# A change to a kernel

A Trainium2 kernel in raw Bass. Each change is traced through the code before it is run; then its result is given, and at the end why.

## The inputs

From the reference program:

~~~python
kernel_name = 'mk_seq_postln_d1_jaxref_r4_17ef04'
~~~

The reference program's inputs, by name, type and shape:

~~~text
L0_attn_x: float32 [32, 512, 256]
L0_attn_Wk: float32 [256, 256]
L0_attn_Wv: float32 [256, 256]
L0_attn_Wr: float32 [256, 256]
L0_attn_Wo: float32 [256, 256]
L0_attn_spatial_decay: float32 [256]
L0_attn_spatial_first: float32 [256]
L0_attn_mix_k: float32 [256]
L0_attn_mix_v: float32 [256]
L0_attn_mix_r: float32 [256]
L0_ffn_attention_mask: float32 [4, 1, 1024, 1024]
L0_ffn_position_ids: int32 [4, 1024]
L0_ffn_router_w: float32 [256, 1]
L0_ffn_router_b: float32 [1]
L0_ffn_wq: float32 [256, 256]
L0_ffn_wk: float32 [256, 256]
L0_ffn_wv: float32 [256, 256]
L0_ffn_wo: float32 [256, 256]
L0_ffn_w1: float32 [256, 1024]
L0_ffn_w2: float32 [1024, 256]
L0_ffn_ln1: float32 [256]
L0_ffn_ln2: float32 [256]
~~~

## The kernel

This version passes the check below. Parts that the changes do not touch are left out, as marked.

~~~python
import concourse.bass as bass
from concourse import mybir
from contextlib import ExitStack
import numpy as np
def rwkv_then_selected_block_kernel(nc, x_chan, w_attn, columns, mask_rows, positions,
                                    router_w, router_b, w_qk, w_v, w_o, w_up, w_down,
                                    out):
    fp32 = mybir.dt.float32
    i32 = mybir.dt.int32
    u32 = mybir.dt.uint32
    ALU = mybir.AluOpType
    ACT = mybir.ActivationFunctionType
    AX = mybir.AxisListType
    P = 128
    B, C, T = x_chan.shape
    CC = C // P
    TJ = T // P
    HALF = C // 4
    EPS = 1e-5
    RING = 4
    DEN_EXP = 32
    LN2 = 0.6931471805599453
    K = T // 8
    KC = K - 1
    NP = B // 2
    H, HD = 16, 16
    F = w_up.shape[1]
    FC = F // P
    GP = 2
    NG = NP // GP
    MASK_ACT = 13
    SEQS = ((0, 16), (16, 28), (28, 32))
    SA = 16
    S = 1024
    MB = positions.shape[1] // TJ
    TWO_PI_INV = 0.15915494309189535
    C1, C2, C3 = 6.28125, 0.0019340515136718750, 1.2556659146474e-06
    PI = 3.1415925
    HALF_PI = 1.5707963267948966
    MAGIC = 12582912.0
    NEG = -3.0e38
    ctx = ExitStack()
    with ctx:
        def sb(name, shape, dt=fp32):
            return ctx.enter_context(nc.sbuf_tensor(name, shape, dt))
        def sem(name):
            return ctx.enter_context(nc.semaphore(name))
# ... lines 48 to 64 left out
        MEAN, VAR, DOT, VE, VN, S1, S2 = range(7)
        stats_all = sb("stats_all", [P, B, TJ, 7])
        weights = sb("weights", [P, TJ, B])
        meansq = sb("meansq", [P, B, TJ])
        tokval = sb("tokval", [P, B, TJ, 4])
        ptok = sb("ptok", [P, MB * TJ], i32)
        kept = sb("kept", [P, 4, C])
        ARENA = 27520
        arena = sb("arena", [P, ARENA])
        top = [0]
        def place(*shape):
            n = 1
            for s in shape:
                n *= s
            a = arena[:, top[0]:top[0] + n]
            top[0] += n
            assert top[0] <= ARENA, top[0]
            if len(shape) == 2:
                a = a.rearrange("p (a b) -> p a b", b=shape[1])
            elif len(shape) == 3:
                a = a.rearrange("p (a b c) -> p a b c", b=shape[1], c=shape[2])
            return a
        def both(*shape):
            return [place(*shape), place(*shape)]
        xt = [place(TJ, C) for _ in range(RING)]
        st6 = both(TJ, 6)
        stat = both(TJ, 7)
        nm = both(TJ)
        xc = [place(CC, T) for _ in range(RING)]
        MIXED = top[0]
        xm = both(3, T)
        ek = place(CC, T)
        er = both(CC, T)
        aa = place(CC, T)
        bb = place(CC, T)
        num = both(CC, T)
        den = both(CC, T)
        ld = both(CC, T)
        gg = both(CC, T)
        LAST = 5 * T
        assert top[0] <= ARENA - LAST
        top[0] = ARENA - LAST
        diff = place(T)
        xs = [place(T) for _ in range(RING)]
        flat = den[0].rearrange("p a b -> p (a b)")
        NT = MB * TJ * HD // 2
        ang = flat[:, 0:NT]
        trn = flat[:, NT:3 * NT].rearrange("p (a n) -> p a n", a=2)
        trt = flat[:, 3 * NT:5 * NT].rearrange("p (a n) -> p a n", a=2)
        ps = ctx.enter_context(nc.psum_tensor("ps", [P, 8, 512], fp32))
        f32r = mybir.dt.float32r
        OHS = NP * TJ * P
        halves = sb("halves", [P, 14336], f32r)
        oh = halves[:, 0:OHS].rearrange("p (n j k) -> p n j k", j=TJ, k=P)
        oh32 = oh.bitcast(fp32)
        tok_halves = halves[:, OHS:OHS + B * TJ * 8].rearrange("p (b j a) -> p b j a", j=TJ, a=8)
        trig_halves = halves[:, OHS + B * TJ * 8:OHS + B * TJ * 8 + MB * TJ * 32].rearrange("p (t a) -> p t a", a=32)
        def half_at(at, a, b):
            return halves[:, at:at + a * b].rearrange("p (a b) -> p a b", b=b)
# ... lines 124 to 141 left out
        slot_of = sb("slot_of", [P, TJ, SA])
        pcol_i = sb("pcol_i", [P, 1], i32)
        pcol = sb("pcol", [P, 2])
        hind = sb("hind", [P, 2])
        seq_i = sb("seq_i", [P, NP], i32)
        seq = sb("seq", [P, NP])
        rowb = sb("rowb", [P, NP])
        mskb = sb("mskb", [P, NP])
        slot_i = sb("slot_i", [P, K], i32)
        slot_no = sb("slot_no", [P, K])
        thr = sb("thr", [P, NP])
        sel = sb("sel", [P, 2, NP])
        rowf = sb("rowf", [P, 2, NP])
        row_i = sb("row_i", [P, NP], i32)
        msk_i = sb("msk_i", [P, NP], i32)
        slot_halves = sb("slot_halves", [P, NP, 8])
        slotval = sb("slotval", [P, NP, 4])
        inv = sb("inv", [P, HD // 2])
        trig_part = sb("trig_part", [P, 4, 2 * HD])
        trg = sb("trg", [P, 2, NP, HD // 2])
        blk = sb("blk", [P, P // HD])
        bm = sb("bm", [P, 2])
        tcol = sb("tcol", [P, TJ])
        norm2 = [sb("norm2_0", [P, 3]), sb("norm2_1", [P, 3])]
        fst = sb("fst", [P, 2, GP, 10])
        dtick = sb("dtick", [P, 1])
        top[0] = 0
        h2T = place(CC, NP * P)
        x1 = place(NP, C)
        top[0] = MIXED
        hn = both(C)
        hnT = both(CC, P)
        rq = both(2 * C)
        rtmp = place(2 * C)
        qT = both(CC, P)
        mall = place(NP, K)
        mrt = place(TJ, P)
        x_later = place(NP - 4, C)
        mx = both(H)
        rd = both(H)
        squares = place(C)
        osb = both(C)
        oT = both(CC, P)
        hn2 = both(C)
        after_small = top[0]
        kblk = [place(CC, 2 * P) for _ in range(2)]
        sc = ewb.rearrange("p a (h k) -> p (a h) k", k=K)
        pT = both(H // 2, P)
        pr = both(H, K)
        mask_ring = [place(T) for _ in range(3)]
        VB = RING * H * 34
        assert top[0] <= ARENA - VB, top[0]
        top[0] = ARENA - VB
        vblk = [place(2, H // 2 * 34) for _ in range(RING)]
        top[0] = after_small
        uT = both(FC, GP * P)
        x2 = both(GP, C)
        share = both(GP, C)
        top[0] = MIXED
        outr = place(NP, C)
        w_stage = wa.rearrange("p a b c -> p (a b c)")
        def mrow(q):
            return wa[:, q, :, :].rearrange("p c o -> p (c o)") if q < 3 else mask_ring[q % 3]
# ... lines 205 to 250 left out
        nm_done = sem("nm_done")
# ... lines 252 to 276 left out
        x_made = sem("x_made")
# ... lines 278 to 307 left out
        x1_done = sem("x1_done")
# ... lines 309 to 340 left out
        def u_of(g):
            return u_halves[1 if g.n == NG - 1 else 0]
        def first_part_over(eng):
            for k in range(RING):
                eng.wait_ge(row_out[k], 16 * (B // RING))
        block = ctx.enter_context(nc.Block())
        DEPTH = 3
        LOOPED = 4
        def periods(eng, period):
            for k in range(RING):
                period(At(0, k))
            with eng.Fori(1, LOOPED) as i:
                for k in range(RING):
                    period(At(i, k))
        def last_periods(period, first=LOOPED * RING, past=B + DEPTH):
            for n in range(first, past):
                period(At(n // RING, n % RING))
        PICK = 16
        def mask_bank(q):
            return 0 if q < 2 else 7
# ... lines 361 to 366 left out
        def pair(n):
            return At(n // RING, n % RING)
        class At:
# ... lines 370 to 373 left out
            def back(self, d):
                return At(self.i, self.k - d, self.ring)
            def exists(self):
                return not isinstance(self.n, int) or 0 <= self.n < B
            def below(self, count):
# ... lines 379 to 381 left out
            def had(self, d):
                return not isinstance(self.n, int) or self.n >= d
# ... lines 384 to 387 left out
        def _(sp):
# ... lines 389 to 404 left out
            def period(at):
                if at.back(-2).exists():
                    load_channels(at.back(-2))
                if at.had(3) and at.back(3).exists():
                    store_rows(at.back(3))
            sp.dma_start(ptok[:, :], positions).then_inc(pos_in, 16)
# ... lines 411 to 427 left out
        def _(pool):
# ... lines 429 to 478 left out
            def gather_rows(q, batch):
                pool.wait_ge(idx_ready, batch)
                past = SEQS[group_of(q)][1]
                for k in range(RING):
                    pool.wait_ge(row_out[k], 16 * len(range(k, past, RING)))
                g.indirect_dma_start(xsel(q), None, out_rows[0:past * T, :],
                                     bass.IndirectOffsetOnAxis(ap=row_i[:, q:q + 1], axis=0)).then_inc(rows_in[q % 8], 16)
            def gather_mask(q):
                if q >= 6:
                    pool.wait_ge(mt_turned, q - 2)
                g.indirect_dma_start(mrow(q), None, mask_rows,
                                     bass.IndirectOffsetOnAxis(ap=msk_i[:, q:q + 1], axis=0)).then_inc(mrow_in[q % 3], 16)
            def normed(q):
                pool.wait_ge(rows_in[q % 8], 16 * (q // 8 + 1))
                if q >= 2:
                    pool.wait_ge(hn_turned, q - 1)
                g.tensor_scalar(hn[q % 2], xsel(q), slotval[:, q, 2:3], None, ALU.mult).then_inc(hn_made, 1)
            def x_of(q):
                pool.wait_ge(hn_made, q + 1)
                g.tensor_scalar(xsel(q), xsel(q), slotval[:, q, 0:1], None, ALU.mult).then_inc(x_made, 1)
# ... lines 499 to 518 left out
            def split_weight(n):
                hi, lo = ((wup_hi, wup_lo), (wdn_hi, wdn_lo))[n // 4]
                part = slice(512 * (n % 4), 512 * (n % 4 + 1))
                pool.wait_ge(w_rounded, n // 2 + 1)
                g.tensor_tensor(lo.rearrange("p c o -> p (c o)")[:, part], w_stage[:, part], hi.rearrange("p c o -> p (c o)")[:, part].bitcast(fp32),
                                ALU.subtract).then_inc(w_split, 1)
            def period(at):
                nxt = at.back(-1)
                if nxt.exists():
                    differences_of(nxt)
                if isinstance(at.n, int) and at.n == B - 1:
                    attention_begun()
                if at.had(1) and at.back(1).exists():
                    gate_of(at.back(1))
                if nxt.exists():
                    mixes_of(nxt)
                if isinstance(at.n, int) and at.n == B - 1:
                    value_tiles_cleared()
                if at.exists():
                    log_sum_of(at)
                if at.had(2) and at.back(2).exists():
                    scale_of(at.back(2))
                if not isinstance(at.n, int):
# ... lines 542 to 544 left out
                        gather_rows(q, 1)
                if at.n == 30:
                    gather_rows(3, 2)
            def attention_begun():
                pool.wait_ge(r_ready, B - 1)
                for q in range(2):
                    normed(q)
                    x_of(q)
                pool.wait_ge(k_ready, B)
                gather_mask(0)
            periods(pool, period)
            last_periods(period, past=B)
            pool.wait_ge(r_ready, B)
            gather_mask(1)
            gate_of(At(0, B - 1))
            gather_mask(2)
            def scores_padded():
                pool.wait_ge(y_ready, B)
                for par in range(2):
                    g.memset(pr[par][:, :, KC:K], 0.0).then_inc(zeros_made, 1)
            for q in range(NP + 4):
                if 4 <= q:
                    normed2(q - 4)
                if q < NP:
                    rope_end(q)
                if q == 12:
                    for late in range(14, NP):
                        gather_rows(late, 6)
                if q + 2 < NP:
                    normed(q + 2)
                    x_of(q + 2)
                if q == 0:
                    scale_of(At(0, B - 2))
                    scores_padded()
                if q == 1:
                    scale_of(At(0, B - 1))
                    gather_rows(4, 2)
                    gather_rows(5, 2)
                if q == 3:
                    gather_rows(6, 3)
                    gather_rows(7, 3)
                if q == 5:
                    for late in range(8, 11):
                        gather_rows(late, 4)
                if q == 7:
                    for late in range(11, 14):
                        gather_rows(late, 5)
                if q + 3 < 14:
                    gather_mask(q + 3)
                if q == 12:
                    for late in range(14, NP):
                        gather_mask(late)
                if q in (11, 12, 16, 17):
                    for n in range(2):
                        split_weight({11: 0, 12: 2, 16: 4, 17: 6}[q] + n)
            def store(q):
                pool.wait_ge(outr_ready, q + 1)
                g.indirect_dma_start(out_rows, bass.IndirectOffsetOnAxis(ap=row_i[:, q:q + 1], axis=0),
                                     outr[:, q, :], None).then_inc(scattered, 16)
            for group in range(NG - 1):
                pool.wait_ge(x2_var_ready, GP * (group + 1))
                g.tensor_tensor(fst[:, group % 2, :, 9], fst[:, group % 2, :, 8], mhalf[:, 0:GP], ALU.pow).then_inc(x2_pow_done, GP)
                for q in range(GP * group, GP * group + GP):
                    store(q)
            for i in range(GP):
                q = NP - GP + i
                pool.wait_ge(x2_var_ready, q + 1)
                g.tensor_tensor(fst[:, (NG - 1) % 2, i, 9:10], fst[:, (NG - 1) % 2, i, 8:9], mhalf[:, 0:1], ALU.pow).then_inc(x2_pow_done, 1)
                store(q)
            pool.wait_ge(scattered, 16 * NP)
        @block.tensor
        def _(pe):
            mm = nc.tensor.matmul
            def keep_warm(bank, count):
                for _ in range(count):
                    mm(ps[:, bank, 0:P], ident[:, :], ident[:, :], start=True, stop=True)
            def projections(s):
                pe.wait_ge(mixed, s.n + 1)
                if isinstance(s.n, int) and s.n == 1:
                    pe.wait_ge(w1_split, 1)
                for m, bank, ready, used in ((0, psK, k_ready, den_done), (1, psV, v_ready, num_done), (2, psR, r_ready, clamp_done)):
                    if s.had(1):
                        pe.wait_ge(used, s.n)
                    if m == 2 and isinstance(s.n, int):
                        selection_read(s.n)
                    for o in range(CC):
                        out_part = slice(o * P, (o + 1) * P)
                        mm(bank[:, o, :], wa[:, m, 0, out_part], xm[s.par][:, m, :], start=True, stop=False)
                        if isinstance(s.n, int) and s.n == 0:
                            last = mm(bank[:, o, :], wa[:, m, 1, out_part], xc[s.k][:, 1, :], start=False, stop=True)
                            continue
# ... lines 636 to 650 left out
            def period(at):
                if at.exists():
                    projections(at)
                if at.had(1) and at.back(1).exists():
                    outputs(at.back(1))
                if isinstance(at.n, int):
# ... lines 657 to 686 left out
            def selection(n):
                if n == 19 or 27 <= n <= 30:
                    pe.wait_ge(clamp_done, n + 1)
                if n == 19:
                    weights_turn(0)
                if n == 27:
                    slots_turn(0, 5, 0)
                if 28 <= n <= 29:
                    picks(3 * (n - 28), 3 * (n - 28) + 3, 4, 0)
                if n == 30:
                    weights_turn(1)
# ... lines 698 to 711 left out
            def mask_turn(at):
                pe.wait_ge(mrow_in[at.n % 3], 16 * (at.n // 3 + 1))
                if at.n < 2:
                    pe.wait_ge(num_done, B)
                if at.had(1):
                    pe.wait_ge(mt_copied, at.n)
                if at.had(3):
                    pe.wait_ge(sub_done, at.n - 2)
                for j in range(TJ):
                    last = nc.tensor.transpose(ps[:, 2 + j // 2, 256 + j % 2 * P:256 + (j % 2 + 1) * P],
                                               mrow(at.n)[:, j * P:(j + 1) * P], ident[:, :])
                last.then_inc(mt_turned, 1)
            def mask_pick(at):
                pe.wait_ge(mt_copied, at.n + 1)
                if at.had(1):
                    pe.wait_ge(mall_done, at.n)
                if at.n >= 2:
                    pe.wait_ge(rope_part, at.n)
                for j in range(TJ):
                    last = mm(ps[:, mask_bank(at.n), 384:512], mrt[:, j, :], oh32[:, at.n, j, :], start=(j == 0), stop=(j == TJ - 1))
                last.then_inc(mask_picked, 1)
            def project_qk(at):
                pe.wait_ge(hnT_done, at.n + 1)
                if at.had(1):
                    pe.wait_ge(mall_done, at.n + 1)
                    pe.wait_ge(rope_part, at.n)
                if at.n >= 5:
                    pe.wait_ge(h2T_done, at.n - 4)
                if at.n == 1:
                    pe.wait_ge(y_read, B)
                for c in range(CC):
                    last = mm(ps[:, qk_bank(at.n), :], hnT[at.par][:, c, :], wqk[:, c, :], start=(c == 0), stop=(c == CC - 1))
                last.then_inc(qk_ready, 1)
            def project_v(at):
                if at.had(3):
                    pe.wait_ge(o_done, at.n - 2)
                for c in range(CC):
                    last = mm(ps[:, 4, 0:C], hnT[at.par][:, c, :], wv[:, c, :], start=(c == 0), stop=(c == CC - 1))
                last.then_inc(v_projected, 1)
# ... lines 751 to 757 left out
            def o_turn(at):
                pe.wait_ge(o_done, at.n + 1)
                selection_b_read(at.n + 3)
                if at.had(1):
                    pe.wait_ge(x1_done, at.n)
                for c in range(CC):
                    last = nc.tensor.transpose(ps[:, 6, c * P:(c + 1) * P], osb[at.par][:, c * P:(c + 1) * P], ident[:, :])
                last.then_inc(o_turned, 1)
            def hn_turn(at):
                pe.wait_ge(hn_made, at.n + 1)
                if at.had(1):
                    pe.wait_ge(hnT_done, at.n)
                if at.had(2):
                    pe.wait_ge(qT_done, at.n - 1)
                    pe.wait_ge(kblk_done, at.n - 1)
                for c in range(CC):
                    last = nc.tensor.transpose(ps[:, 5, c * P:(c + 1) * P], hn[at.par][:, c * P:(c + 1) * P], ident[:, :])
                last.then_inc(hn_turned, 1)
# ... lines 776 to 795 left out
            def values(at, v_before):
                pe.wait_ge(pT_done, at.n + 1)
                pe.wait_ge(vblk_done, v_before)
                for b in range(2):
                    for hp in range(H // 2):
                        last = mm(ps[b * K:(b + 1) * K, 4, hp * 34:(hp + 1) * 34], pT[at.par][:, hp % 4 * CC + hp // 4, b * K:(b + 1) * K],
                                  vblk[at.k][:, b, hp * 34:(hp + 1) * 34], start=True, stop=True)
                last.then_inc(pv_ready, 1)
# ... lines 804 to 828 left out
                if n == 10:
                    slots_turn(2, 6, 256)
                if n == 11:
                    picks(14, NP, 6, 256)
            def selection_b_read(n):
                if n == 3:
                    pe.wait_ge(values_kept, 3)
                if n == 4:
                    pe.wait_ge(slots_copied, 2)
                    pe.wait_ge(w_copied, 3)
                if n == 5:
                    pe.wait_ge(values_kept, 4)
                if n == 7:
                    pe.wait_ge(values_kept, 5)
                if n == 11:
                    pe.wait_ge(slots_copied, 3)
                if n == 12:
                    pe.wait_ge(values_kept, 6)
            def att_period(n):
                at = pair(n)
                if n + 1 < NP:
                    mask_turn(pair(n + 1))
                project_qk(at)
                if 2 <= n:
                    p_turn(pair(n - 2))
                project_v(at)
                if 3 <= n:
                    o_turn(pair(n - 3))
                scores(pair(n - 1))
                if n + 1 < NP:
                    hn_turn(pair(n + 1))
                    mask_pick(pair(n + 1))
                if 2 <= n:
                    values(pair(n - 2), n + 1)
                if 4 <= n:
                    hn2_turn(pair(n - 4), n + 1)
                qk_turn(at, min(n + 2, NP))
                if 3 <= n:
                    project_o(pair(n - 3))
                if n == 2:
                    selection_b(n)
            def closing_period(n):
                if n < NP + 2:
                    p_turn(pair(n - 2))
                if n < NP + 3:
                    o_turn(pair(n - 3))
                pe.wait_ge(qT_done, NP)
                pe.wait_ge(kblk_done, NP)
                keep_warm(5, 10)
                if n == NP:
                    scores(pair(n - 1))
                hn2_turn(pair(n - 4), NP)
                if n < NP + 2:
                    values(pair(n - 2), NP)
                pe.wait_ge(h2T_done, n - 3)
                if n == NP + 2:
                    up(At(0, 0, 2), 2, 4)
                if n < NP + 3:
                    project_o(pair(n - 3))
                if n == NP + 1:
                    pe.wait_ge(w_split, 4)
                    pe.wait_ge(pT_done, NP)
                    up(At(0, 0, 2), 0, 2)
            pe.wait_ge(w2_in, 3 * 16)
            pe.wait_ge(clamp_done, B)
            pe.wait_ge(den_done, B)
            hn_turn(pair(0))
            mask_turn(pair(0))
            project_qk(pair(0))
            project_v(pair(0))
            hn_turn(pair(1))
            mask_pick(pair(0))
            outputs(At(0, B - 1))
            qk_turn(pair(0), 2)
            mask_turn(pair(1))
            mask_pick(pair(1))
            def up(g, first=0, past=FC // 2):
                pe.wait_ge(h2_split, g.n + 1)
                for k in range(first, past):
                    if g.had(1):
                        pe.wait_ge(gelu_done, FC // 2 * (g.n - 1) + k + 1)
                    for h in range(2):
                        chunk = slice((2 * k + h) * P, (2 * k + h + 1) * P)
                        for c in range(CC):
                            for t, (w, x) in enumerate(((wup_hi, h2_hi), (wup_hi, h2_lo), (wup_lo, h2_hi))):
                                last = mm(ps[:, k, h * GP * P:(h + 1) * GP * P], w[:, c, chunk], x[g.par][:, c, :],
                                          start=(c == 0 and t == 0), stop=(c == CC - 1 and t == 2))
                    last.then_inc(up_ready, 1)
            def down(g):
                pe.wait_ge(u_split, g.n + 1)
                u_hi, u_lo = u_of(g)
                if g.had(2):
                    pe.wait_ge(x2_read, GP * (g.n - 1))
                for i in range(GP):
                    for f in range(FC):
                        for t, (x, w) in enumerate(((u_hi, wdn_hi), (u_hi, wdn_lo), (u_lo, wdn_hi))):
                            last = mm(ps[:, 4 + 2 * g.par + i, 0:C], x[:, f, i * P:(i + 1) * P], w[:, f, :],
                                      start=(f == 0 and t == 0), stop=(f == FC - 1 and t == 2))
                    last.then_inc(down_ready, 1)
            def mlp_period(g):
# ... lines 929 to 938 left out
        def _(act):
# ... lines 940 to 975 left out
            def evacuation_of(s):
# ... lines 977 to 979 left out
                a.activation(xt[s.k][:, :, :], psY[:, :, :], ACT.Copy).then_inc(y_read, 1)
            def variances_of(s):
                act.wait_ge(aggr_done, s.n + 1)
                a.activation(stat[s.par][:, :, VE], stat[s.par][:, :, VAR], ACT.Copy, bias=EPS)
                a.activation(stat[s.par][:, :, VN], stat[s.par][:, :, VAR], ACT.Copy, scale=1.0 + EPS / 4, bias=EPS * EPS / 4)
                a.activation(stat[s.par][:, :, MEAN], stat[s.par][:, :, MEAN], ACT.Copy, scale=-1.0).then_inc(t2_done, 1)
            def logs_of(s):
                act.wait_ge(t2_done, s.n + 1)
                if s.had(2):
                    act.wait_ge(rows_done, s.n - 1)
                a.activation(stat[s.par][:, :, S1:S2 + 1], stat[s.par][:, :, VE:VN + 1], ACT.Ln).then_inc(logs_done, 1)
            def roots_of(s):
                act.wait_ge(logs_done, s.n + 1)
                a.activation(stat[s.par][:, :, S1:S2 + 1], stat[s.par][:, :, S1:S2 + 1], ACT.Exp, scale=-0.5).then_inc(s2_done, 1)
            def rows_of(s):
                act.wait_ge(nm_done, s.n + 1)
                for j in range(TJ):
                    last = a.activation(xt[s.k][:, j, :], xt[s.k][:, j, :], ACT.Identity,
                                        scale=stat[s.par][:, j, S2:S2 + 1], bias=nm[s.par][:, j:j + 1])
                last.then_inc(rows_done, 1)
# ... lines 1000 to 1005 left out
            def hnT_copy(at):
                act.wait_ge(hn_turned, at.n + 1)
                if at.had(2):
                    act.wait_ge(v_projected, at.n - 1)
                for c in range(CC):
                    last = a.activation(hnT[at.par][:, c, :], ps[:, 5, c * P:(c + 1) * P], ACT.Copy, scale=gains[:, 0, c:c + 1])
                last.then_inc(hnT_done, 1)
            def period(at):
                if at.exists():
                    exp_k_of(at)
                if at.had(1) and at.back(1).exists():
                    reciprocal_of(at.back(1))
                if at.back(-1).exists():
                    differences_scaled(at.back(-1))
                if at.had(2) and at.back(2).exists():
                    variances_of(at.back(2))
                if at.exists():
                    exp_r_of(at)
                if at.had(2) and at.back(2).exists():
                    logs_of(at.back(2))
                if at.exists():
                    ln_den_of(at)
                if at.had(2) and at.back(2).exists():
                    roots_of(at.back(2))
                if at.exists():
                    ln_gate_of(at)
                if isinstance(at.n, int) and at.n == B - 1:
                    hnT_copy(pair(0))
                if at.had(1) and at.back(1).exists():
                    evacuation_of(at.back(1))
                if at.had(3) and at.back(3).exists() and not (isinstance(at.n, int) and at.n == B - 1):
                    rows_of(at.back(3))
                if isinstance(at.n, int) and at.n in (19, 30):
                    rms_of({19: 0, 30: 1}[at.n])
            def v_copy(at):
                act.wait_ge(v_projected, at.n + 1)
                if at.had(RING):
                    act.wait_ge(pv_ready, at.n - RING + 1)
                for b in range(2):
                    for h in range(2):
                        dst = vblk[at.k][h * K:(h + 1) * K, b, :].rearrange("p (n d) -> p n d", d=34)[:, :, h * HD:(h + 1) * HD]
                        src = ps[b * K:(b + 1) * K, 4, 0:C].rearrange("p (n d) -> p n d", d=2 * HD)[:, :, h * HD:(h + 1) * HD]
                        last = a.activation(dst, src, ACT.Copy)
                last.then_inc(vblk_done, 1)
# ... lines 1050 to 1056 left out
            def q_copy(at):
                act.wait_ge(qk_turned, at.n + 1)
                if at.had(2):
                    act.wait_ge(scores_ready, at.n - 1)
                a.activation(qT[at.par].rearrange("p c k -> p (c k)"), ps[:, 5, 0:CC * P], ACT.Copy).then_inc(qT_done, 1)
            def k_copy(at):
                for h in range(2):
                    last = a.activation(kblk[at.par][:, :, h * P:(h + 1) * P], ps[:, 5, CC * P:2 * CC * P].rearrange("p (c k) -> p c k", c=CC),
                                        ACT.Copy, scale=bm[:, h:h + 1])
                last.then_inc(kblk_done, 1)
            def pT_copy(at):
                act.wait_ge(p_turned, at.n + 1)
                if at.had(2):
                    act.wait_ge(pv_ready, at.n - 1)
                a.activation(pT[at.par].rearrange("p n k -> p (n k)"), ps[:, 0:2, :].rearrange("p b k -> p (b k)"), ACT.Copy).then_inc(pT_done, 1)
            def oT_copy(at):
                act.wait_ge(o_turned, at.n + 1)
                a.activation(oT[at.par].rearrange("p c k -> p (c k)"), ps[:, 6, 0:C], ACT.Copy).then_inc(oT_done, 1)
            def norm2_of(at):
                act.wait_ge(x1_done, at.n + 1)
                a.activation(squares, x1[:, at.n, :], ACT.Square, accum_out=norm2[at.par][:, 0:1]).then_inc(ssq2_done, 1)
                act.wait_ge(ssq2_done, at.n + 1)
                a.activation(norm2[at.par][:, 1:2], norm2[at.par][:, 0:1], ACT.Ln, scale=1.0 / C, bias=lnbias[:, 1:2]).then_inc(ln2_done, 1)
                act.wait_ge(ln2_done, at.n + 1)
                a.activation(norm2[at.par][:, 2:3], norm2[at.par][:, 1:2], ACT.Exp, scale=-0.5).then_inc(rstd2_done, 1)
            def weight_rounded(n):
                hi = (wup_hi, wdn_hi)[n // 2]
                part = slice(1024 * (n % 2), 1024 * (n % 2 + 1))
                act.wait_ge(w_staged, 16 * (n // 2 + 1))
                if n == 2:
                    act.wait_ge(mask_picked, NP)
                a.activation(hi.rearrange("p c o -> p (c o)")[:, part], w_stage[:, part], ACT.Copy).then_inc(w_rounded, 1)
            def mask_keep(at):
                act.wait_ge(mask_picked, at.n + 1)
                for b in range(2):
                    block = slice(b * K, (b + 1) * K)
                    last = a.activation(mall[block, at.n, :], ps[block, mask_bank(at.n), 384 + b * K:384 + (b + 1) * K], ACT.Copy)
                last.then_inc(mall_done, 1)
            def h2T_copy(at):
                act.wait_ge(hn2_turned, at.n + 1)
                for c in range(CC):
                    last = a.activation(h2T[:, c, bass.ts(at.n, P)], ps[:, 7, c * P:(c + 1) * P], ACT.Copy, scale=gains[:, 1, c:c + 1])
                last.then_inc(h2T_done, 1)
            def gelu_of(g):
                if g.had(2):
                    act.wait_ge(u_split, g.n - 1)
                for k in range(FC // 2):
                    act.wait_ge(up_ready, FC // 2 * g.n + k + 1)
                    a.activation(uT[g.par][:, 2 * k:2 * k + 2, :].rearrange("p f n -> p (f n)"), ps[:, k, :], ACT.Gelu_apprx_tanh).then_inc(gelu_done, 1)
            def mask_copy(at):
                act.wait_ge(mt_turned, at.n + 1)
                act.wait_ge(mask_picked, at.n)
                a.activation(mrt.rearrange("p (a c) k -> p a (c k)", a=2), ps[:, 2:4, 256:512], ACT.Copy).then_inc(mt_copied, 1)
            def att_period(n):
                at = pair(n)
                if n == 2:
                    rows_of(At(0, B - 1))
                if n == 4:
                    first_part_over(act)
                if 2 <= n + 1 < MASK_ACT:
                    mask_copy(pair(n + 1))
                if 4 <= n:
                    norm2_of(pair(n - 4))
                if n == NP + 3:
                    a.preload_act_table(ACT.Gelu_apprx_tanh)
                    gelu_of(At(0, 0, 2))
                if 2 <= n < NP + 2:
                    pT_copy(pair(n - 2))
                if n < NP:
                    v_copy(at)
                if n == 1:
                    variances_of(At(0, B - 1))
                    rows_of(At(0, B - 3))
                    logs_of(At(0, B - 1))
                    rows_of(At(0, B - 2))
                    roots_of(At(0, B - 1))
                if 3 <= n < NP + 3:
                    oT_copy(pair(n - 3))
                if n + 1 < NP:
                    hnT_copy(pair(n + 1))
                    mask_keep(pair(n + 1))
                if 4 <= n:
                    h2T_copy(pair(n - 4))
                if 1 <= n < NP + 1:
                    exp_p(pair(n - 1))
                if n < NP:
                    q_copy(at)
                    k_copy(at)
                if n in (10, 11, 15, 16):
                    weight_rounded({10: 0, 11: 1, 15: 2, 16: 3}[n])
            periods(act, period)
            last_periods(period, past=B)
            act.wait_ge(bm_made, 1)
            act.wait_ge(zeros_made, 2 * RING)
            reciprocal_of(At(0, B - 1))
            hnT_copy(pair(1))
            v_copy(pair(0))
            variances_of(At(0, B - 2))
            rows_of(At(0, B - 4))
            logs_of(At(0, B - 2))
            roots_of(At(0, B - 2))
            mask_keep(pair(0))
            evacuation_of(At(0, B - 1))
            q_copy(pair(0))
            k_copy(pair(0))
            mask_keep(pair(1))
            for n in range(1, NP + 4):
                if n == 4:
                    rms_of(2)
                att_period(n)
            for g in range(1, NG):
                gelu_of(At(g // 2, g % 2, 2))
        @block.vector
        def _(dve):
            v = nc.vector
            for k in range(RING):
                v.memset(xs[k][0:HALF, 0:1], 0.0).then_inc(edges_zero, 1)
# ... lines 1174 to 1181 left out
            HF = HD // 2
# ... lines 1183 to 1248 left out
            def products_of(s):
                dve.wait_ge(v_ready, s.n + 1)
                dve.wait_ge(ek_done, s.n + 1)
                v.tensor_tensor(psV[:, :, :], ek[:, :, :], psV[:, :, :], ALU.mult).then_inc(ekv_done, 1)
# ... lines 1253 to 1259 left out
            def clamp_of(s):
                dve.wait_ge(er_done, s.n + 1)
                if s.had(2):
                    dve.wait_ge(sum_done, s.n - 1)
                v.tensor_scalar(er[s.par][:, :, :], psR[:, :, :], 2.0 ** 62, None, ALU.min).then_inc(clamp_done, 1)
            def num_of(s):
                dve.wait_ge(ekv_done, s.n + 1)
                for c in range(CC):
                    v.tensor_tensor_scan(aa[:, c, 1:T], ewb[:, c, 0:T - 1], psV[:, c, 0:T - 1], 0.0, ALU.mult, ALU.add).then_inc(scan_a_done, 1)
                if s.had(2):
                    dve.wait_ge(g_ready, s.n - 1)
                for c in range(CC):
                    dve.wait_ge(scan_a_done, CC * s.n + c + 1)
                    last = v.scalar_tensor_tensor(num[s.par][:, c, :], psV[:, c, :], euw[:, 0, c:c + 1], aa[:, c, :], ALU.mult, ALU.add)
                last.then_inc(num_done, 1)
            def statistics_of(s):
                par = s.par
                dve.wait_ge(y_read, s.n + 1)
                if s.had(2):
                    dve.wait_ge(stats_kept, s.n - 1)
                for j in range(TJ):
                    last = v.bn_stats(st6[par][:, j, :], xt[s.k][:, j, :])
                last.then_inc(bn_done, 1)
                for j in range(TJ):
                    if j == 0:
                        dve.wait_ge(num_done, min(s.n + 2, B) if isinstance(s.n, int) else s.n + 2)
                        if s.had(1):
                            dve.wait_ge(aggr_done, s.n)
                    if j == TJ - 1:
                        dve.wait_ge(bn_done, s.n + 1)
                    y = xt[s.k][:, j, :] if isinstance(s.n, int) and s.n == B - 1 else psY[:, j, :]
                    last = v.tensor_tensor_reduce((aa, bb)[j // 2][:, j % 2, 1:1 + C], y, rwb[:, :], 1.0, 0.0, ALU.mult, ALU.add,
                                                  stat[par][:, j, 2:3])
                last.then_inc(dot_done, 1)
                for j in range(TJ):
                    last = v.bn_aggr(stat[par][:, j, 0:2], st6[par][:, j, :])
                last.then_inc(aggr_done, 1)
            def period(at):
                if at.exists():
                    den_scan_of(at)
                    den_of(at)
                    products_of(at)
                    clamp_of(at)
                    num_of(at)
                if isinstance(at.n, int):
                    selection(at.n)
                if at.had(1) and at.back(1).exists():
                    statistics_of(at.back(1))
            def token_weights(g):
                group = slice(*SEQS[g])
                dve.wait_ge(stats_kept, SEQS[g][1])
                dot, var, sc1, vn, sc2 = (stats_all[:, group, :, i] for i in (DOT, VAR, S1, VN, S2))
                w = weights[:, :, group].rearrange("p j b -> p b j")
                v.tensor_tensor(w, dot, sc1, ALU.mult)
                v.tensor_tensor(meansq[:, group, :], var, sc1, ALU.mult)
                link(v.tensor_tensor(tokval[:, group, :, 0], vn, sc2, ALU.mult))
                v.tensor_scalar(w, w, rbb[:, 0:1], None, ALU.add).then_inc(w_ready, 1)
                v.tensor_tensor(meansq[:, group, :], meansq[:, group, :], sc1, ALU.mult).then_inc(meansq_ready, 1)
                link(v.tensor_tensor(tokval[:, group, :, 0], tokval[:, group, :, 0], sc1, ALU.mult))
                v.tensor_copy(tokval[:, group, :, 1], w)
            def token_halves(g):
                group = slice(*SEQS[g])
                dve.wait_ge(rms_done, g + 1)
                link(v.tensor_tensor(tokval[:, group, :, 2], tokval[:, group, :, 0], meansq[:, group, :], ALU.mult))
                hi, lo = tok_halves[:, group, :, 0:4], tok_halves[:, group, :, 4:8]
                link(v.tensor_copy(hi, tokval[:, group, :, :]))
                v.tensor_tensor(lo, tokval[:, group, :, :], hi.bitcast(fp32), ALU.subtract).then_inc(toks_split, 1)
            def rows_in_use(g):
                return slice(0, SEQS[g][1] - SEQS[g][0])
            def weights_copied(g):
                rows = rows_in_use(g)
                dve.wait_ge(w_turned, g + 1)
                if g >= 1:
                    dve.wait_ge(slots_turned, g)
                if g == 2:
                    for j in range(TJ):
                        last = v.tensor_copy(wsrc[rows, j * P:(j + 1) * P], ps[32 * j:32 * j + rows.stop, 6, 384:512])
                else:
                    last = v.tensor_copy(wsrc[rows, :], ps[rows, 4 + g, :])
                last.then_inc(w_copied, 1)
                dve.wait_ge(w_copied, g + 1)
            def top_round(g, n):
                rows, eight = rows_in_use(g), slice(8 * n, 8 * n + 8)
                before = wsrc if n == 0 else wseq[(n - 1) % 2]
                link(v.max(topv[rows, eight], before[rows, :]))
                if n < K // 8 - 1:
                    link(v.match_replace(wseq[n % 2][rows, :], topv[rows, eight], before[rows, :], NEG))
# ... lines 1347 to 1369 left out
            def one_hot(q):
                b = 2 * q - SEQS[group_of(q)][0]
                v.tensor_tensor(oh[:, q, :, :].rearrange("p j (h k) -> p j h k", h=2),
                                slot_of[:, :, b:b + 2].unsqueeze(3).to_broadcast([P, TJ, 2, K]),
                                slot_no[:, :].unsqueeze(1).unsqueeze(1).to_broadcast([P, TJ, 2, K]), ALU.is_equal).then_inc(oh_made, 1)
# ... lines 1375 to 1393 left out
            def selection(n):
                if n == 18:
                    token_weights(0)
                if n == 19:
                    weights_copied(0)
                    top_round(0, 0)
                if n == 20:
                    token_halves(0)
                    top_round(0, 1)
                if 21 <= n <= 24:
                    top_round(0, n - 19)
                if n == 24:
                    top_round(0, 6)
                if n == 25:
                    top_round(0, 7)
                    slots_chosen(0, 0)
                if n == 26:
                    slots_chosen(0, 1)
                if n == 27:
                    slots_copied_of(0, 5, 0)
                if 28 <= n <= 29:
                    keep_values(3 * (n - 28), 3 * (n - 28) + 3, 4, 0, n - 27)
                if 27 <= n <= 28:
                    for q in range(3 * (n - 27), 3 * (n - 27) + 3):
                        one_hot(q)
                if n == 29:
                    token_weights(1)
                if n == 30:
                    weights_copied(1)
                    top_round(1, 0)
                if n == 31:
                    top_round(1, 1)
            periods(dve, period)
            last_periods(period, past=B)
            def mask_copy(at):
                dve.wait_ge(mt_turned, at.n + 1)
                if at.n == 0:
                    dve.wait_ge(sum_done, B - 1)
                if at.had(1):
                    dve.wait_ge(mask_picked, at.n)
                v.tensor_copy(mrt.rearrange("p (a c) k -> p a (c k)", a=2), ps[:, 2:4, 256:512]).then_inc(mt_copied, 1)
            def softmax_in(at):
                dve.wait_ge(scores_ready, at.n + 1)
                dve.wait_ge(mall_done, at.n + 1)
                if at.had(1):
                    dve.wait_ge(exp_done, at.n)
                mask = mall[:, at.n, :].unsqueeze(1).unsqueeze(1).to_broadcast([P, 4, 4, K])
                raw = ps[:, 0:4, 0:256].rearrange("p t (h k) -> p t h k", k=K)
                v.tensor_tensor(raw, raw, mask, ALU.add).then_inc(s_done, 1)
                dve.wait_ge(s_done, at.n + 1)
                v.tensor_reduce(mx[at.par].rearrange("p (t h) -> p t h", t=4), raw[:, :, :, 0:KC], AX.X, ALU.max).then_inc(mx_done, 1)
                dve.wait_ge(mx_done, at.n + 1)
                v.tensor_tensor(sc.rearrange("p (t h) k -> p t h k", t=4)[:, :, :, 0:KC], raw[:, :, :, 0:KC],
                                mx[at.par].rearrange("p (t h) -> p t h", t=4).unsqueeze(3).to_broadcast([P, 4, 4, KC]),
                                ALU.subtract).then_inc(sub_done, 1)
            def rope(at):
                dve.wait_ge(qk_ready, at.n + 1)
                if at.had(2):
                    dve.wait_ge(qk_turned, at.n - 1)
                if at.had(1):
# ... lines 1454 to 1477 left out
            def selection_early(n):
                if n == 3:
                    keep_values(6, 8, 6, 256, 3)
                    slots_chosen(1, 1)
                if n == 4:
                    slots_copied_of(1, 6, 256)
                    weights_copied(2)
                    for q in range(8, 11):
                        one_hot(q)
                if n == 5:
                    keep_values(8, 11, 6, 256, 4)
                if n == 6:
                    top_round(2, 1)
                if n == 7:
                    keep_values(11, 14, 6, 256, 5)
                if n == 8:
                    top_round(2, 5)
                if n == 9:
                    top_round(2, 7)
                if n == 10:
                    slots_chosen(2, 1)
                if n == 11:
                    slots_copied_of(2, 6, 256)
                    one_hot(14)
                    one_hot(15)
                if n == 12:
                    keep_values(14, NP, 6, 256, 6)
            def selection_late(n):
                if n == 1:
                    top_round(1, 4)
                    top_round(1, 5)
                    token_halves(1)
                if n == 2:
                    top_round(1, 6)
                    top_round(1, 7)
                    slots_chosen(1, 0)
                    token_weights(2)
                if n == 4:
                    top_round(2, 0)
                    token_halves(2)
                if n == 5:
                    for q in range(11, 14):
                        one_hot(q)
                if n == 6:
                    top_round(2, 2)
                if n == 7:
                    top_round(2, 3)
                    top_round(2, 4)
                if n == 8:
                    top_round(2, 6)
                if n == 9:
                    slots_chosen(2, 0)
                if n == 12:
                    v.tensor_copy(sel[:, 0, :], slotval[:, :, 1])
                    link(v.tensor_tensor(sel[:, 1, :], slotval[:, :, 1], thr[:, :], ALU.is_gt))
                    v.tensor_scalar(sel[:, 1, :], sel[:, 1, :], -1.0, 2.0, ALU.mult, ALU.add)
            def split_h2(g):
                dve.wait_ge(h2T_done, GP * (g.n + 1))
                if g.had(2):
                    dve.wait_ge(up_ready, FC // 2 * (g.n - 1))
                full = h2T[:, :, bass.ts(g.n, GP * P)]
                v.tensor_copy(h2_hi[g.par], full).then_inc(h2_rounded, 1)
                dve.wait_ge(h2_rounded, g.n + 1)
                v.tensor_tensor(h2_lo[g.par], full, h2_hi[g.par].bitcast(fp32), ALU.subtract).then_inc(h2_split, 1)
            def att_period(n):
                at = pair(n)
                if MASK_ACT <= n + 1 < NP:
                    mask_copy(pair(n + 1))
                if n < NP:
                    rope(at)
                selection_early(n)
                if 1 <= n < NP + 1:
                    softmax_in(pair(n - 1))
                if 2 <= n < NP + 2:
                    output_of(pair(n - 2))
                if 3 <= n < NP + 3:
                    residual(pair(n - 3))
                selection_late(n)
                if n == NP:
                    split_h2(At(0, 0, 2))
                    split_h2(At(0, 1, 2))
            mask_copy(pair(0))
            rope(pair(0))
            one_hot(6)
            one_hot(7)
            top_round(1, 2)
            top_round(1, 3)
            mask_copy(pair(1))
            statistics_of(At(0, B - 1))
            for n in range(1, NP + 4):
                att_period(n)
            def split_u(g):
                dve.wait_ge(gelu_done, FC // 2 * (g.n + 1))
                u_hi, u_lo = u_of(g)
                if g.n == NG - 1:
                    dve.wait_ge(up_ready, FC // 2 * NG)
                elif g.had(1):
                    dve.wait_ge(down_ready, GP * g.n)
                v.tensor_copy(u_hi, uT[g.par]).then_inc(u_rounded, 1)
                dve.wait_ge(u_rounded, g.n + 1)
                v.tensor_tensor(u_lo, uT[g.par], u_hi.bitcast(fp32), ALU.subtract).then_inc(u_split, 1)
            def mlp_period(g):
                if g.back(-2).below(NG):
                    split_h2(g.back(-2))
                if g.back(-1).below(NG):
                    shares(g.back(-1))
                    split_u(g.back(-1))
                if g.n < NG - 1:
                    finish(g, range(GP))
                else:
                    for i in range(GP):
                        finish(g, range(i, i + 1))
            def shares(g):
                own = slice(GP * g.n, GP * g.n + GP)
                if g.had(2):
# ... lines 1593 to 1620 left out
def kernel(**inputs):
# ... lines 1622 to 1644 left out
    aps = [nc.dram_tensor(n, a.shape, mb.dt.from_np(a.dtype), kind="ExternalInput").ap() for n, a in arrays.items()]
    out = nc.dram_tensor("out", x.shape, mb.dt.float32, kind="ExternalOutput").ap()
# ... lines 1647 to 1649 left out
~~~

## The check

Each version is built for the chip and then run in the instruction-level simulator with its race detector on. The run must end, and the outputs must be finite and agree with the reference within bounds. A version can fail by a data race, a semaphore race, a deadlock, NaN or inf, wrong values, a read of memory that it has not written, or a refusal by the build. The simulator fills memory that was never written with NaN and refuses most reads of bytes that still belong to an earlier tile.

## Change 1, to the kernel above

~~~diff
--- before.py
+++ after.py
@@ -570,6 +570,7 @@
                 if q == 12:
                     for late in range(14, NP):
                         gather_rows(late, 6)
+                        gather_mask(late)
                 if q + 2 < NP:
                     normed(q + 2)
                     x_of(q + 2)
@@ -591,9 +592,6 @@
                         gather_rows(late, 5)
                 if q + 3 < 14:
                     gather_mask(q + 3)
-                if q == 12:
-                    for late in range(14, NP):
-                        gather_mask(late)
                 if q in (11, 12, 16, 17):
                     for n in range(2):
                         split_weight({11: 0, 12: 2, 16: 4, 17: 6}[q] + n)
@@ -854,9 +852,10 @@
                 project_v(at)
                 if 3 <= n:
                     o_turn(pair(n - 3))
+                if n + 1 < NP:
+                    hn_turn(pair(n + 1))
                 scores(pair(n - 1))
                 if n + 1 < NP:
-                    hn_turn(pair(n + 1))
                     mask_pick(pair(n + 1))
                 if 2 <= n:
                     values(pair(n - 2), n + 1)
@@ -893,8 +892,8 @@
             pe.wait_ge(clamp_done, B)
             pe.wait_ge(den_done, B)
             hn_turn(pair(0))
+            project_qk(pair(0))
             mask_turn(pair(0))
-            project_qk(pair(0))
             project_v(pair(0))
             hn_turn(pair(1))
             mask_pick(pair(0))
@@ -1109,32 +1108,27 @@
                 a.activation(mrt.rearrange("p (a c) k -> p a (c k)", a=2), ps[:, 2:4, 256:512], ACT.Copy).then_inc(mt_copied, 1)
             def att_period(n):
                 at = pair(n)
-                if n == 2:
-                    rows_of(At(0, B - 1))
-                if n == 4:
-                    first_part_over(act)
                 if 2 <= n + 1 < MASK_ACT:
                     mask_copy(pair(n + 1))
-                if 4 <= n:
+                if n == NP + 3:
                     norm2_of(pair(n - 4))
-                if n == NP + 3:
                     a.preload_act_table(ACT.Gelu_apprx_tanh)
                     gelu_of(At(0, 0, 2))
                 if 2 <= n < NP + 2:
                     pT_copy(pair(n - 2))
                 if n < NP:
                     v_copy(at)
-                if n == 1:
-                    variances_of(At(0, B - 1))
-                    rows_of(At(0, B - 3))
-                    logs_of(At(0, B - 1))
-                    rows_of(At(0, B - 2))
-                    roots_of(At(0, B - 1))
+                if 4 <= n < NP + 3:
+                    norm2_of(pair(n - 4))
                 if 3 <= n < NP + 3:
                     oT_copy(pair(n - 3))
                 if n + 1 < NP:
                     hnT_copy(pair(n + 1))
                     mask_keep(pair(n + 1))
+                if n == 1:
+                    variances_of(At(0, B - 1))
+                if n == 4:
+                    first_part_over(act)
                 if 4 <= n:
                     h2T_copy(pair(n - 4))
                 if 1 <= n < NP + 1:
@@ -1142,6 +1136,12 @@
                 if n < NP:
                     q_copy(at)
                     k_copy(at)
+                if n == 1:
+                    rows_of(At(0, B - 3))
+                    logs_of(At(0, B - 1))
+                    roots_of(At(0, B - 1))
+                if n in (2, 3):
+                    rows_of(At(0, B - 4 + n))
                 if n in (10, 11, 15, 16):
                     weight_rounded({10: 0, 11: 1, 15: 2, 16: 3}[n])
             periods(act, period)
@@ -1301,10 +1301,10 @@
                     products_of(at)
                     clamp_of(at)
                     num_of(at)
+                if at.had(1) and at.back(1).exists():
+                    statistics_of(at.back(1))
                 if isinstance(at.n, int):
                     selection(at.n)
-                if at.had(1) and at.back(1).exists():
-                    statistics_of(at.back(1))
             def token_weights(g):
                 group = slice(*SEQS[g])
                 dve.wait_ge(stats_kept, SEQS[g][1])
@@ -1421,8 +1421,6 @@
                 if n == 30:
                     weights_copied(1)
                     top_round(1, 0)
-                if n == 31:
-                    top_round(1, 1)
             periods(dve, period)
             last_periods(period, past=B)
             def mask_copy(at):
@@ -1504,10 +1502,12 @@
                     keep_values(14, NP, 6, 256, 6)
             def selection_late(n):
                 if n == 1:
+                    top_round(1, 2)
+                    top_round(1, 3)
                     top_round(1, 4)
-                    top_round(1, 5)
                     token_halves(1)
                 if n == 2:
+                    top_round(1, 5)
                     top_round(1, 6)
                     top_round(1, 7)
                     slots_chosen(1, 0)
@@ -1560,8 +1560,7 @@
             rope(pair(0))
             one_hot(6)
             one_hot(7)
-            top_round(1, 2)
-            top_round(1, 3)
+            top_round(1, 1)
             mask_copy(pair(1))
             statistics_of(At(0, B - 1))
             for n in range(1, NP + 4):
~~~

### Trace

1. Hunks in order.
- Pool, `q == 12`: `gather_mask(14)` and `gather_mask(15)` move up, interleaved with `gather_rows`, ahead of `normed(14)`. Touches `mask_ring`, `mrow_in[2]`, `mrow_in[0]`, `mt_turned`.
- PE `att_period`: `hn_turn(n+1)` (bank 5, `hn_made`, `hn_turned`) moves ahead of `scores(n-1)`.
- PE prologue: `project_qk(0)` moves ahead of `mask_turn(0)`. Touches `qk_bank(0)`, banks 2-3.
- ACT `att_period`: `norm2_of` moves after `v_copy`; `variances_of(31)`, `first_part_over` and the `rows_of` 29, 30, 31 move later. Touches `stat`, `nm`, `xt`, `squares`.
- DVE `period`: `statistics_of` moves ahead of `selection`.
- DVE: `top_round(1, 1..5)` are redistributed. Touches `wsrc`, `wseq`, `topv`.

2. Mask gathers. Can row 14 overwrite a row still in use? `mrow(14)` is `mask_ring[2]`, last used by 11. `pe.wait_ge`-side turning of 11 gives `mt_turned` 12, and `pool.wait_ge(mt_turned, q - 2)` asks 12. For 15 it asks 13, and 12 was the last user of slot 0. `msk_i` for these pairs: each mask gather sits after a `gather_rows(late, 6)` that waits `idx_ready`, as before. `mrow_in[2]` stands at a consumed 64 before its next add, so the count is unambiguous.
Deadlock? `mask_turn(12)` opens PE period 11; it needs `mt_copied` 12 (ACT period 10), `sub_done` 10 and `gather_mask(12)` (Pool q=9). Nothing there needs `normed(14)`, which feeds PE period 13. No cycle.

3. `hn_turn(n+1)` before `scores(n-1)`. Is bank 5 free? Its previous contents are `qk_turn(n-1)`, read by `q_copy` and `k_copy`. `hn_turn` waits `qT_done` and `kblk_done` at `at.n - 1` = n, which counts pairs 0..n-1, and `hnT_done` n+1. The buffer guard travels with the function.
The new cost is that `scores(n-1)` sits behind `hn_made` n+2, made at Pool q = n-1. Trip n=1: `normed(2)` at q=0 precedes `scale_of(30)`, so it needs `rope_end(0)`, `rows_in[2]` 16 and `hn_turned` 1. Trip n=3: `normed(4)` at q=2 lies behind `scale_of(31)`, which needs ACT period 1. Trip n=13: `normed(14)` lies behind `idx_ready` 6, produced around DVE period 12, whose printed PE needs are period 12 and earlier. Trip n=14: `normed(15)` lies behind `split_weight` 2 and 3, needing `w_rounded` 2 from ACT period 11. All sources precede period n on their engines.
For a general n, Pool q=n-1 begins with `normed2(n-5)`, fed by `norm2_of(n-5)` in ACT period n-1. That now follows `pT_copy(n-3)` and `v_copy(n-1)`, which need `p_turn` and `project_v` of PE period n-1, both issued earlier on PE. It closes.

4. Prologue. `mask_turn(0)` carried `num_done, B`; does `project_qk(0)` lose a needed wait? `qk_bank` is left out. Constraints from printed lines: banks 2-3 columns 256.. hold `mask_turn(0)` and a full 512-column projection there would formerly have overwritten it; bank 4 is `project_v`, bank 5 `hn_turn`; banks 6-7 are taken by `outputs(31)` later, with `y_read` guarded only at `at.n == 1`. That leaves 0 or 1, the banks beside the preceding `pe.wait_ge(den_done, B)`. So `num_done` was not its guard, as far as the printed lines show. `wqk` is covered by `w2_in`, `hnT` by `hnT_done` 1.
`rope(0)` on DVE still follows `mask_copy(0)`, which waits `mt_turned`, so its writes over the old `xm` area are not released sooner. `hnT_copy(0)` sits in ACT's period 31 and needs only `hn_turn(0)`, so the swap makes no cycle.

5. ACT `norm2_of` and `first_part_over`. For n = 4..18 `norm2_of(n-4)` still precedes `h2T_copy(n-4)`; at n=19 it runs in the first branch and is excluded below, so all sixteen pairs run once. At n=4 it now writes `squares` before `first_part_over`. Offsets: MIXED is 8304, so `squares` spans 16048..16304, inside old `bb` (15472..16496). Its last first-part user is `statistics_of(31)`; `dot_done` precedes `aggr_done`, which ACT awaited in `variances_of(31)`. `h2T` (0..4096, over `xt`) is still written only after `first_part_over`.

6. Late rows. `logs_of(31)` waits `rows_done` 30, and `rows_of(29)` is placed just before it, giving 30. `At(0, B - 4 + n)` gives 30 at n=2 and 31 at n=3: 28, 29, 30, 31 in order. `nm_done` 31 comes from Pool q=0, 32 from q=1. `scale_of(31)` needs roots at the end of ACT period 1; that period needs `exp_p(0)`, `qk_turn(1)` and `mask_pick(2)`, none of which needs `scale_of(31)`, since `rope_end(1)` and `normed(3)` precede it on Pool. `token_weights(2)` in DVE period 2 waits for 32 kept and gets it.

7. Does anything overwrite `stat` or `nm` before the delayed `rows_of(31)`? `x1` begins at 4096, and `st6`, `stat`, `nm` fill 4096..4208, so `x1[:, 0, :]` covers them. `residual(0)` runs in DVE period 3, and `rows_of(31)` moved from the start of ACT period 2 to the end of period 3. Formerly `oT_copy(0)` ordered them; now that chain no longer does. The body of `residual` is left out. `first_part_over(eng)` is defined outside the engines and takes an engine, which fits a second caller, but the printed lines do not show it. A race here is possible and not established.
If DVE does wait for all `row_out` there, is there a cycle? ACT period 3 needs `softmax_in(2)`, before `residual(0)` on DVE; `qk_turn(3)`, needing `rope(3)`, also before; `hnT_copy(4)` and `mask_keep(4)`. None needs `residual(0)`. It would finish.

8. `statistics_of(n-1)` before `selection(n)`. It waits `y_read` n, from ACT period n, and `num_done` n+1, already issued. PE issues `outputs(n-1)` before the int-only branch in period n, and `clamp_of(n)` always preceded `selection(n)`, so `selection_read(n)` could not depend on it. At n=30 `rms_of(1)` needs `token_weights(1)` of period 29 and follows `evacuation_of(29)`. Its scratch is `aa`, `bb`, `st6`, `stat`; `num_of(n)` is awaited through `num_done`. No cycle.

9. Top rounds: round 0 at n=30, 1 in the prologue, 2, 3, 4 in late(1), 5, 6, 7 in late(2), then `slots_chosen(1, 0)`. Eight rounds, with `wseq` parity in sequence; `wsrc` is not rewritten until `weights_copied(2)` at n=4. Complete.

10. Weighing: no printed line yields a certain fault. The riskiest new access is `rows_of(31)` reading `stat` and `nm` while `residual(0)` may write `x1[:, 0, :]`; only an unseen wait, suggested by the parameter of `first_part_over`, closes it. The `logs_of` guard, the ring counts and the bank 5 waits hold. The forecast is a pass, with a data race as the alternative.

Verdict before the run: it passes the check (chance of passing: 70 in 100).

### Result

The version failed with a data race.

~~~text
RaceCondition: Single-core race (core 0)
READ(arena) without proper synchronization with prior op WRITE(arena) which is DVE instruction #1026, but this READ is only synchronized with DVE instructions through #1023.
Prior Instruction I-7974 : DVE TensorTensor wait:S[x_made]>=1 out=[dt.float32@arena_set+4096:[[27520, 128], [1, 256]]] in=[dt.float32@ps_set+3072:[[4096, 128], [1, 256]], dt.float32@kept_set:[[1024, 128], [1, 256]]] op=AluOpType.add  update:S[x1_done]++1
Current Instruction I-6082 : ACT Activation wait:S[nm_done]>=32 out=[dt.float32@arena_set+3072:[[27520, 128], [1, 256]]] in=[dt.float32@arena_set+3072:[[27520, 128], [1, 256]], dt.float32@arena_set+4204:[[27520, 128], [1, 1]], dt.float32@arena_set+4178:[[27520, 128], [1, 1]], 0] func=ActivationFunctionType.Identity 
  Fi
~~~

## Trying a fix

Step 7 found it: DVE #1026 is `residual(0)` adding into `x1[:, 0, :]` at 4096. `nm_done` 32 marks the read as `rows_of(31)`, using `nm` 4204 and `stat` 4178. It must precede `oT_copy(0)` in ACT order, so `rows_of(31)` joins `rows_of(30)` at period 2's end.

~~~diff
--- before.py
+++ after.py
@@ -1141,6 +1141,7 @@
                     logs_of(At(0, B - 1))
                     roots_of(At(0, B - 1))
-                if n in (2, 3):
-                    rows_of(At(0, B - 4 + n))
+                if n == 2:
+                    rows_of(At(0, B - 2))
+                    rows_of(At(0, B - 1))
                 if n in (10, 11, 15, 16):
                     weight_rounded({10: 0, 11: 1, 15: 2, 16: 3}[n])
~~~

`oT_copy(0)` in ACT period 3 now follows both late rows, and `project_o(0)` and `residual(0)` likely wait on it through their data. Rows stay in the order 28 to 31. `nm_done` 32 comes from Pool `q == 1`, which needs only the roots of ACT period 1, so no cycle appears. The main remaining risk is a second race, hidden by this one, in the moved `first_part_over` or in `project_qk(0)`. Chance of passing: 82 in 100.

The patched version passed the check.

The pass confirms the reorder. It cures the fault: row 31's reads go ahead of `oT_copy(0)`. "It must precede" is too strong, since a DVE wait on `rows_done` 32 would also serve. "Needs only the roots" is false: `rope_end(1)` and `normed(3)` come first. The order through `project_o` was guessed. Given up: row 31's place in period 3. The overlap stays; no hunk was tested alone, nor was a chip run.

## Why change 1 failed

The rule is that bytes placed twice need an order from the last read of the old tile to the first write of the new one. In the passing kernel `rows_of(At(0, B - 1))` opened ACT period 2, ahead of `oT_copy(pair(0))` in period 3. ScalarE is strict FIFO by the Trainium skill, and the residual of pair 0 likely needs that copy through `project_o`, so the write came last.

A chip could go wrong too: the skill calls unsynchronised access by independent engines a real hazard, and a scale or bias overwritten by `x1` would spoil row 31 (not run).

The trace in hindsight. Step 7 found the exact pair, the overlap and the lost order through `oT_copy(0)`, then step 10 let a possible unseen `first_part_over` call on DVE outweigh it. That call was assumed from the parameter in `def first_part_over(eng)`.

The printed lines lean the other way. ACT in the passing kernel calls `first_part_over(act)` at `n == 4`, ahead of `norm2_of`, which waits `x1_done`. If `residual(0)` had already waited for every `row_out`, that ACT wait would be largely redundant. The reported race speaks against it too: such a wait would hold the write until row 31 was stored, and so until its reads were over. The old place of `rows_of(At(0, B - 1))`, ahead of the ACT copies of period 3, gave the order. Besides `oT_copy(pair(0))`, the copies `pT_copy(pair(1))` and `v_copy(pair(3))` may carry it: `values(pair(1), 4)` waits for both and stands ahead of `project_o(pair(0))` on TensorE. The bodies of `project_o`, `output_of` and `residual` are left out, so whether any of these three copies carries the order is not shown. The end of period 2, where the patch puts row 31, is ahead of all three copies.

Step 4 states that `outputs(31)` takes banks 6 and 7; the printed lines do not give the banks of `psY`, so that elimination was weaker than worded. The address sums in steps 5 and 7 recount correctly.

To carry over. When a read is moved later on its queue past an instruction that feeds another engine's write, and the read's buffer shares bytes with that write, treat the order as lost unless a printed wait restores it.
